# A change to a kernel

A Trainium2 kernel in Tile for eight cores. Each change is traced through the code before it is run; then its result is given, and at the end why.

## The inputs

From the reference program:

~~~python
kernel_name = 'mk_audio_tower_d1_tok_audfeat512_r4_236433'
~~~

The reference program's inputs, by name, type and shape, before any split over the cores:

~~~text
x: bfloat16 [16, 64, 750]
L0_tok_w1: bfloat16 [202, 808]
L0_tok_b1: bfloat16 [808]
L0_tok_w2: bfloat16 [808, 128]
L0_tok_b2: bfloat16 [128]
L0_attn_W_qkv: bfloat16 [128, 1536]
L0_attn_W_out: bfloat16 [512, 128]
L0_attn_b_out: bfloat16 [128]
L0_ffn_Wr: bfloat16 [128, 8]
L0_ffn_W1: bfloat16 [8, 128, 512]
L0_ffn_b1: bfloat16 [8, 512]
L0_ffn_W2: bfloat16 [8, 512, 128]
L0_ffn_b2: bfloat16 [8, 128]
~~~

## The kernel

This version passes the check below.

~~~python
import math
import ml_dtypes
import numpy as np
import concourse.bass as bass
from concourse import mybir
from concourse.kernels.custom_comms.mesh import tile_mesh_allgather_device
F32 = mybir.dt.float32
F16 = mybir.dt.float16
BF = mybir.dt.bfloat16
ALU = mybir.AluOpType
AF = mybir.ActivationFunctionType
AX = mybir.AxisListType.X
GROUPS = [list(range(8))]
TINY = 1e-9
KWAYS = 16
ROUNDS = 5
WARM = 4
FAR = 0.25
PASSES = 10
BRANCHERS = [mybir.EngineType.PE, mybir.EngineType.Activation, mybir.EngineType.DVE, mybir.EngineType.Pool, mybir.EngineType.SP]
def input_shard_spec():
    return {"x": (("core_a", "core_b", "hbm"), None, None)}
def _dft_table():
    n = np.arange(200)[:, None]
    k = np.arange(101)[None, :]
    ang = 2.0 * np.pi * ((n * k) % 200) / 200.0
    c, s = np.cos(ang), -np.sin(ang)
    s[:, 0] = 0.0
    s[:, 100] = 0.0
    full = np.stack([c, s], axis=1)
    hi = full.astype(np.float16)
    lo = (full - hi.astype(np.float64)).astype(np.float16)
    t = np.stack([hi, lo], axis=1).reshape(2, 100, 2, 2, 101)
    return np.ascontiguousarray(t.transpose(1, 0, 2, 3, 4))
def kernel(tc, ins, outs):
    nc = tc.nc
    out = outs[0]
    dft_d = nc.inline_tensor(_dft_table(), name="dft_const")
    id_d = nc.inline_tensor(np.eye(128, dtype=np.float32), name="ident_const")
    sel = np.zeros((128, 4, 128), np.float16)
    for p in range(128):
        m = (p % 64) // 2
        if m < 4:
            sel[p, m, :] = -1.0
    sel_d = nc.inline_tensor(sel, name="sel_const")
    small = np.zeros((128, 64), np.float32)
    small[:, 0] = np.arange(128) % 16 + 1
    small[:, 8:24] = np.arange(128)[:, None] % 16 == np.arange(16)[None, :]
    small[:, 24] = -0.5
    small[:, 25] = TINY
    small[:, 26] = math.e
    small[:, 27] = 0.5
    small[:, 30 : 30 + ROUNDS] = 2.0 / (KWAYS + 1.0) ** np.arange(1, ROUNDS + 1)
    small[:, 28] = np.arange(128) > 0
    small[:, 29] = np.arange(128) == 0
    zero_d = nc.inline_tensor(np.zeros((1, 4096), ml_dtypes.bfloat16), name="zero_const")
    small_d = nc.inline_tensor(small, name="small_const")
    ij = np.add.outer(np.arange(9), np.arange(9)).astype(np.float32)
    ij[0, 0] = 1e-30
    rec_d = nc.inline_tensor(np.tile((1.0 / ij).reshape(1, 81), (128, 1)).astype(np.float32), name="rec_const")
    with (
        tc.sbuf_pool(name="const", bufs=1) as cst,
        tc.sbuf_pool(name="work", bufs=2) as wk,
        tc.sbuf_pool(name="one", bufs=1) as one,
        tc.psum_pool(name="ps", bufs=1) as pp,
    ):
        def ps2(shape, dtype=F32):
            return pp.tile(shape, dtype, name="pwide", tag="pwide", bufs=2)
        def psr(shape, dtype=F32):
            return pp.tile(shape, dtype, name="prow", tag="prow", bufs=2)
        def ps1(shape, dtype=F32):
            return pp.tile(shape, dtype, name="pnarrow", tag="pnarrow", bufs=2)
        nc.scalar.preload_act_table_set("natural_log_exp_and_others")
        xt = one.tile([128, 800], BF, name="xt")
        nc.sync.dma_start(out=xt[:, 0:750], in_=ins["x"][:].rearrange("b c f -> (b c) f"))
        idf = cst.tile([128, 128], F32, name="idf")
        nc.scalar.dma_start(out=idf[:], in_=id_d[:, :])
        dft = cst.tile([100, 2, 2, 2, 101], F16, name="dft")
        nc.scalar.dma_start(out=dft[:], in_=dft_d[:])
        small = cst.tile([128, 64], F32, name="small")
        nc.scalar.dma_start(out=small[:], in_=small_d[:, :])
        w1t = cst.tile([102, 2, 808], BF, name="w1t")
        w1 = ins["L0_tok_w1"]
        nc.sync.dma_start(out=w1t[0:101, 0, :], in_=w1[0:101, :])
        nc.sync.dma_start(out=w1t[0:101, 1, :], in_=w1[101:202, :])
        nc.sync.dma_start(out=w1t[101:102, 0, :], in_=ins["L0_tok_b1"][:].unsqueeze(0))
        w2t = cst.tile([102, 8, 128], BF, name="w2t")
        nc.sync.dma_start(out=w2t[0:101, :, :], in_=ins["L0_tok_w2"][:].rearrange("(m p) d -> p m d", p=101))
        nc.sync.dma_start(out=w2t[101:102, 0, :], in_=ins["L0_tok_b2"][:].unsqueeze(0))
        wqkv = cst.tile([128, 1536], BF, name="wqkv")
        nc.sync.dma_start(out=wqkv[:], in_=ins["L0_attn_W_qkv"][:, :])
        wo = cst.tile([128, 4, 128], BF, name="wo")
        nc.sync.dma_start(out=wo[:], in_=ins["L0_attn_W_out"][:].rearrange("(m p) d -> p m d", p=128))
        rec = cst.tile([128, 81], F32, name="rec")
        nc.sync.dma_start(out=rec[:], in_=rec_d[:, :])
        sel = cst.tile([128, 4, 128], F16, name="sel")
        nc.sync.dma_start(out=sel[:], in_=sel_d[:])
        bout = cst.tile([128, 128], BF, name="bout")
        nc.sync.dma_start(out=bout[:], in_=ins["L0_attn_b_out"][:].partition_broadcast(128))
        wr = cst.tile([128, 8], BF, name="wr")
        nc.sync.dma_start(out=wr[:], in_=ins["L0_ffn_Wr"][:, :])
        wr0 = cst.tile([128, 8], BF, name="wr0")
        nc.sync.dma_start(out=wr0[:], in_=ins["L0_ffn_Wr"][0, :].partition_broadcast(128))
        fw1 = cst.tile([128, 8, 512], BF, name="fw1")
        nc.sync.dma_start(out=fw1[1:128], in_=ins["L0_ffn_W1"][:, 1:128, :].rearrange("e d f -> d e f"))
        nc.sync.dma_start(out=fw1[0:1], in_=ins["L0_ffn_b1"][:].unsqueeze(0))
        g1_0 = one.tile([128, 8, 4, 256], BF, name="g1_0")
        fw0 = g1_0[:, 0:4].rearrange("p a c t -> p (a c t)").rearrange("p (e f) -> p e f", e=8)
        nc.sync.dma_start(out=fw0[1:128], in_=ins["L0_ffn_W1"][:, 0, :].partition_broadcast(127))
        nc.sync.dma_start(out=fw0[0:1], in_=zero_d[:, :].rearrange("o (e f) -> o e f", e=8))
        fw2 = cst.tile([128, 8, 4, 128], BF, name="fw2")
        nc.sync.dma_start(out=fw2[:], in_=ins["L0_ffn_W2"][:].rearrange("e (p c) d -> p e c d", c=4))
        fb2 = cst.tile([8, 128], BF, name="fb2")
        nc.sync.dma_start(out=fb2[:], in_=ins["L0_ffn_b2"][:, :])
        nc.vector.memset(xt[:, 750:800], 0.0)
        ones_h = cst.tile([128, 128], F16, name="ones_h")
        nc.vector.memset(ones_h[:], 1.0)
        warm_in = cst.tile([128, 512], F16, name="warm_in")
        nc.vector.memset(warm_in[:], 1.0)
        def keep_warm(dst, n):
            for _ in range(n):
                nc.tensor.matmul(dst, ones_h[:], warm_in[:, 0 : dst.shape[1]], start=True, stop=True)
        idb = cst.tile([128, 128], BF, name="idb")
        nc.vector.tensor_copy(idb[:], idf[:])
        idh = cst.tile([128, 128], F16, name="idh")
        nc.vector.tensor_copy(idh[:], idf[:])
        featA = one.tile([102, 512], F16, name="featA")
        nc.gpsimd.memset(featA[:], 1.0)
        featB = one.tile([101, 512], F16, name="featB")
        h1T = one.tile([102, 8, 512], F16, name="h1T")
        nc.gpsimd.memset(h1T[:, 0, :], 1.0)
        ones_f = cst.tile([128, 128], F32, name="ones_f")
        nc.gpsimd.memset(ones_f[:], 1.0)
        t16 = [one.tile([128, 128], F16, name=f"t16_{u}") for u in range(4)]
        cnd = [one.tile([128, 8, 2, 9], F32, name=f"cnd_{u}") for u in range(4)]
        rst = cst.tile([128, 16, 9], F32, name="rst")
        nc.gpsimd.memset(rst[:], 1.0)
        nc.gpsimd.memset(rst[:, :, 0:1], 0.0)
        for u in range(4):
            nc.gpsimd.memset(t16[u][:], 0.0)
            nc.gpsimd.memset(cnd[u][:, :, 0, 0:1], -1.0)
            nc.gpsimd.memset(cnd[u][:, :, 1, 0:1], 0.0)
        nc.gpsimd.tensor_scalar_mul(w1t[0:101, 1, :], w1t[0:101, 1, :], -4.0)
        def ln_stats(src):
            st = wk.tile([128, 6], F32, name="st", tag="st", bufs=4)
            mv = wk.tile([128, 2], F32, name="mv", tag="mv", bufs=4)
            nc.vector.bn_stats(st[:], src)
            nc.vector.bn_aggr(mv[:], st[:])
            rs = wk.tile([128, 1], F32, name="rs", tag="rs", bufs=4)
            nc.gpsimd.tensor_scalar_add(rs[:], mv[:, 1:2], 1e-5)
            nc.gpsimd.tensor_tensor(rs[:], rs[:], small[:, 24:25], ALU.pow)
            return src, mv, rs
        def ln_apply(ln, dstT, room=False, ps=ps1):
            src, mv, rs = ln
            xn = wk.tile([128, 128], F16, name="xn", tag="xn", bufs=3)
            nc.vector.tensor_scalar(xn[:], src, mv[:, 0:1], rs[:], ALU.subtract, ALU.mult)
            pq = ps([128, 128], F16)
            nc.tensor.transpose(pq[:], xn[:], idh[:])
            if room:
                nc.scalar.activation(dstT, pq[:], AF.Identity, bias=small[:, 29:30], scale=small[:, 28:29])
            else:
                nc.scalar.copy(dstT, pq[:])
        hres = one.tile([128, 512], F32, name="hres")
        hatt = one.tile([128, 512], F32, name="hatt")
        far = one.tile([128, 32], F32, name="far")
        taus = one.tile([128, 32], F32, name="taus")
        xnT = one.tile([128, 512], F16, name="xnT")
        x2T = one.tile([128, 512], F16, name="x2T")
        wvT = cst.tile([128, 4, 128], BF, name="wvT")
        wvo = cst.tile([128, 2, 4, 128], F16, name="wvo")
        pdft, sqs, rs_, tt, qs = [], {}, {}, {}, {}
        def square(b):
            pd = pdft[b]
            sq = wk.tile([101, 2, 256], F32, name="sq", tag="sq")
            nc.scalar.activation(sq[:], pd[:], AF.Square, bias=small[0:101, 25:26])
            ss = wk.tile([101, 256], F32, name="ss", tag="pb")
            nc.vector.scalar_tensor_tensor(ss[:], sq[:, 0, :], 1e-18, sq[:, 1, :], ALU.max, ALU.add)
            lg = wk.tile([101, 256], F32, name="lg", tag="pa")
            nc.scalar.activation(lg[:], ss[:], AF.Ln)
            r = wk.tile([101, 256], F32, name="r", tag="r")
            nc.scalar.activation(r[:], lg[:], AF.Exp, scale=0.5)
            nc.gpsimd.tensor_copy(featA[0:101, b * 256 : b * 256 + 256], r[:])
            rs_[b] = r
        def half_angle(b):
            pd = pdft[b]
            den = wk.tile([101, 256], F32, name="den", tag="pd")
            ai = wk.tile([101, 256], F32, name="ai", tag="pc")
            nc.scalar.activation(ai[:], pd[:, 1, :], AF.Abs)
            nc.vector.tensor_tensor(den[:], ai[:], rs_[b][:], ALU.add)
            ld = wk.tile([101, 256], F32, name="ld", tag="pa")
            nc.scalar.activation(ld[:], den[:], AF.Ln)
            inv = wk.tile([101, 256], F32, name="inv", tag="pb")
            nc.scalar.activation(inv[:], ld[:], AF.Exp, scale=-1.0)
            return inv
        def tangent(b, inv):
            pd = pdft[b]
            t = wk.tile([101, 256], F32, name="t", tag="pd")
            nc.vector.scalar_tensor_tensor(t[:], pd[:, 0, :], TINY, inv[:], ALU.add, ALU.mult)
            q = wk.tile([101, 256], F32, name="q", tag="pc")
            nc.vector.tensor_scalar(q[:], pd[:, 1, :], 0.0, 0.5, ALU.is_ge, ALU.subtract)
            tt[b], qs[b] = t, q
        def angle(b):
            at = wk.tile([101, 256], F32, name="at", tag="pa")
            nc.scalar.activation(at[:], tt[b][:], AF.Arctan)
            nc.vector.scalar_tensor_tensor(featB[:, b * 256 : b * 256 + 256], at[:], math.pi / 4, qs[b][:], ALU.subtract, ALU.mult)
        def hidden(b, mh):
            cs = slice(b * 256, (b + 1) * 256)
            ph = ps2([101, 4, 256])
            for mm in range(4):
                ms = slice((mh * 4 + mm) * 101, (mh * 4 + mm + 1) * 101)
                nc.tensor.matmul(ph[:, mm, :], w1t[0:102, 0, ms], featA[:, cs], start=True, stop=False)
                nc.tensor.matmul(ph[:, mm, :], w1t[0:101, 1, ms], featB[:, cs], start=False, stop=True)
            nc.scalar.activation(h1T[0:101, mh * 4 : mh * 4 + 4, cs], ph[:], AF.Gelu)
        def embed(b):
            p2 = ps1([128, 2, 128])
            for t in range(2):
                ts_ = slice(b * 256 + t * 128, b * 256 + t * 128 + 128)
                for m in range(8):
                    k = 102 if m == 0 else 101
                    nc.tensor.matmul(p2[:, t, :], h1T[0:k, m, ts_], w2t[0:k, m, :], start=(m == 0), stop=(m == 7))
            return p2
        def norm1_stats(b, p2):
            lns = [ln_stats(p2[:, t, :]) for t in range(2)]
            nc.vector.tensor_tensor(
                hres[:, b * 256 : b * 256 + 256].rearrange("p (t d) -> p t d", t=2), p2[:],
                bout[:].unsqueeze(1).to_broadcast([128, 2, 128]), ALU.add)
            return lns
        def norm1(b, lns):
            for t in range(2):
                ln_apply(lns[t], xnT[:, b * 256 + t * 128 : b * 256 + t * 128 + 128], ps=psr)
        with tc.manual_schedule(engines={mybir.EngineType.PE, mybir.EngineType.DVE}):
            keep_warm(psr([128, 64])[:], 40)
            pt = ps1([100, 2, 4, 128], BF)
            for s in range(4):
                for kc in range(2):
                    nc.tensor.transpose(pt[:, kc, s, :], xt[:, s * 200 + kc * 100 : s * 200 + kc * 100 + 100], idb[:])
            xT = one.tile([100, 2, 2, 2, 64, 2], BF, name="xT")
            for b in range(2):
                for sh in range(2):
                    src = pt[:, :, 2 * sh : 2 * sh + 2, b * 64 : (b + 1) * 64]
                    dst = xT[:, :, b, :, :, sh]
                    if sh == 0:
                        nc.vector.tensor_copy(dst, src)
                    else:
                        nc.scalar.copy(dst, src)
            keep_warm(psr([128, 512])[:], 3)
            for b in range(2):
                pd = ps1([101, 2, 256])
                rhs = xT[:, :, b].rearrange("p k a c d -> p k (a c d)")
                for ri in range(2):
                    for i in range(4):
                        kc, hl = i // 2, i % 2
                        nc.tensor.matmul(pd[:, ri, :], dft[:, kc, hl, ri, :], rhs[:, kc, :], start=(i == 0), stop=(i == 3))
                pdft.append(pd)
            square(0)
            square(1)
            invs = [half_angle(0), half_angle(1)]
            keep_warm(psr([128, 512])[:], 9)
            pw = psr([128, 4, 128], BF)
            for m in range(4):
                nc.tensor.transpose(pw[:, m, :], wqkv[:, 1024 + m * 128 : 1152 + m * 128], idb[:])
            tangent(0, invs[0])
            nc.vector.tensor_copy(wvT[:], pw[:])
            tangent(1, invs[1])
            keep_warm(psr([128, 512])[:], 7)
            pv = ps2([128, 2, 4, 128])
            for m in range(4):
                for hf in range(2):
                    sl = slice(hf * 64, hf * 64 + 64)
                    nc.tensor.matmul(pv[:, hf, m, :], wvT[sl, m, :], wo[sl, m, :], start=True, stop=True)
            nc.vector.tensor_copy(wvo[:, 0], pv[:, 0])
            keep_warm(psr([128, 512])[:], 4)
            angle(0)
            angle(1)
            nc.vector.tensor_copy(wvo[:, 1], pv[:, 1])
            hidden(0, 0)
            hidden(0, 1)
            hidden(1, 0)
            hidden(1, 1)
            p2 = [embed(0), embed(1)]
            stats1 = [norm1_stats(b, p2[b]) for b in range(2)]
            norm1(0, stats1[0])
        w1u = cst.tile([128, 8, 512], F16, name="w1u")
        def fold(*es):
            for e in es:
                nc.gpsimd.tensor_tensor(w1u[:, e, :], fw1[:, e, :], fw0[:, e, :], ALU.subtract)
        ways_h = cst.tile([128, KWAYS], F16, name="ways_h")
        wrd = cst.tile([128, 8], F16, name="wrd")
        wrr = cst.tile([128, 128], F16, name="wrr")
        bnd = cst.tile([128, 1], F32, name="bnd")
        lgx = one.tile([128, 514], F32, name="lgx")
        def router_prep():
            nc.vector.tensor_copy(ways_h[:], small[:, 8 : 8 + KWAYS])
            nc.vector.tensor_tensor(wrd[:], wr[:], wr0[:], ALU.subtract)
            nc.vector.tensor_copy(wrr[:].rearrange("p (e k) -> p e k", k=16), wrd[:].unsqueeze(2).to_broadcast([128, 8, 16]))
            wsq = cst.tile([128, 8], F32, name="wsq")
            nc.vector.tensor_tensor(wsq[:], wr[:], wr[:], ALU.mult)
            wsr = cst.tile([128, 128], F32, name="wsr")
            nc.vector.tensor_copy(wsr[:].rearrange("p (e k) -> p e k", k=16), wsq[:].unsqueeze(2).to_broadcast([128, 8, 16]))
            return wsr
        def router_bound(wsr):
            pn = ps1([128, 1])
            nc.tensor.matmul(pn[:], wsr[:], ones_f[:, 0:1], start=True, stop=True)
            nc.vector.tensor_scalar(bnd[:], pn[:], 128.0 * 1.02, 1e-12, ALU.mult, ALU.add)
            nc.gpsimd.tensor_tensor(lgx[:, 512:513], bnd[:], small[:, 27:28], ALU.pow)
            nc.gpsimd.tensor_scalar_mul(lgx[:, 513:514], lgx[:, 512:513], -1.0)
        qT = one.tile([128, 4, 512], F16, name="qT")
        kT = one.tile([128, 4, 512], F16, name="kT")
        vp = one.tile([128, 2, 2, 8, 128], F16, name="vp")
        def att_qk(b):
            pq, pk = ps2([128, 4, 256]), ps2([128, 4, 256])
            for mp in range(2):
                for w0, p in ((0, pq), (512, pk)):
                    for m in (2 * mp, 2 * mp + 1):
                        nc.tensor.matmul(p[:, m, :], wqkv[:, w0 + m * 128 : w0 + m * 128 + 128], xnT[:, b * 256 : b * 256 + 256], start=True, stop=True)
            return pq, pk
        def att_qk_copy(b, pqk, k_engine):
            for mp in range(2):
                ms, cs = slice(2 * mp, 2 * mp + 2), slice(b * 256, b * 256 + 256)
                nc.scalar.mul(qT[:, ms, cs], pqk[0][:, ms], 0.125)
                if k_engine == "v":
                    nc.vector.tensor_copy(kT[:, ms, cs], pqk[1][:, ms])
                else:
                    nc.scalar.copy(kT[:, ms, cs], pqk[1][:, ms])
        def att_v(b):
            for t in range(2):
                pv = ps2([128, 8, 128])
                for hh in range(2):
                    nc.tensor.matmul(
                        pv[:, hh * 4 : hh * 4 + 4, :].rearrange("p a d -> p (a d)"),
                        xnT[:, b * 256 + t * 128 : b * 256 + t * 128 + 128],
                        wvo[:, hh].rearrange("p a d -> p (a d)"),
                        start=True, stop=True,
                    )
                nc.scalar.copy(vp[:, b, t], pv[:])
        class Unit:
            def __init__(self, u):
                self.u, self.b = u, u // 2
                self.c, self.t16 = cnd[u], t16[u]
                self.q, self.k = qT, kT
                self.pz = {}
            def cols(self):
                return self.queries()
            def keys(self, jt):
                return slice(self.b * 256 + jt * 128, self.b * 256 + jt * 128 + 128)
            def queries(self):
                return slice(self.u * 128, self.u * 128 + 128)
            def rows(self, r):
                mp, hf = r // 2, r % 2
                sl = slice(hf * 64, hf * 64 + 64)
                pz = psr([128, 2, 256])
                for mm in range(2):
                    m = mp * 2 + mm
                    nc.tensor.matmul(pz[:, mm, :], qT[sl, m, self.u * 128 : self.u * 128 + 128], kT[sl, m, self.b * 256 : self.b * 256 + 256], start=True, stop=True)
                self.pz[r] = pz
            def tops(self, r):
                mp, hf = r // 2, r % 2
                for mm in range(2):
                    g = hf * 4 + mp * 2 + mm
                    for a in range(2):
                        nc.vector.max(self.c[:, g, a, 1:9], self.pz[r][:, mm, a * 128 : a * 128 + 128])
            def cands(self):
                cum = wk.tile([128, 8, 2, 9], F32, name="cum", tag="cum")
                nc.vector.tensor_tensor_scan(
                    cum[:].rearrange("p g a i -> p (g a i)"), rst[:].rearrange("p g i -> p (g i)"),
                    self.c[:].rearrange("p g a i -> p (g a i)"), 0.0, ALU.mult, ALU.add)
                self.cb = wk.tile([128, 8, 81], F32, name="cb", tag="cb")
                cb4 = self.cb[:].rearrange("p g (i j) -> p g i j", j=9)
                nc.gpsimd.tensor_tensor(
                    cb4, cum[:, :, 0, :].unsqueeze(3).to_broadcast([128, 8, 9, 9]),
                    cum[:, :, 1, :].unsqueeze(2).to_broadcast([128, 8, 9, 9]), ALU.add)
                nc.gpsimd.tensor_tensor(self.cb[:], self.cb[:], rec[:].unsqueeze(1).to_broadcast([128, 8, 81]), ALU.mult)
            def start(self):
                self.tau = taus[:, self.u * 8 : self.u * 8 + 8]
                nc.vector.reduce_max(self.tau, self.cb[:], AX)
            def tau_rows(self, warm=0):
                self.tau_copy()
                self.tau_turn(warm)
            def tau_copy(self):
                view = self.t16[:].rearrange("p (h m l) -> p h m l", h=2, l=2)
                tv = self.tau.rearrange("p (h m) -> p h m", h=2)
                nc.vector.tensor_copy(view[:, :, 0:4, 0], tv)
                nc.vector.tensor_tensor(view[:, :, 0:4, 1], tv, view[:, :, 0:4, 0], ALU.subtract)
            def tau_turn(self, warm=0):
                ptau = ps1([128, 512])
                keep_warm(ptau[:, 128:512], warm)
                nc.tensor.matmul(ptau[:, 0:128], self.t16[:], idh[:], start=True, stop=True)
                self.tT = wk.tile([128, 128], F16, name="tT", tag="tT", bufs=4)
                nc.scalar.copy(self.tT[:], ptau[:, 0:128])
            def relu_pass(self, engines):
                self.aT = wk.tile([128, 2, 8, 128], F16, name="aT", tag="aT", bufs=3)
                for jt in range(2):
                    pz = ps2([128, 2, 4, 128])
                    for m in range(4):
                        for hf in range(2):
                            sl = slice(hf * 64, hf * 64 + 64)
                            nc.tensor.matmul(pz[:, hf, m, :], sel[sl, m, :], self.tT[sl, :], start=True, stop=False)
                        for hf in range(2):
                            sl = slice(hf * 64, hf * 64 + 64)
                            nc.tensor.matmul(pz[:, hf, m, :], self.k[sl, m, self.keys(jt)], self.q[sl, m, self.cols()], start=False, stop=True)
                    src = pz[:].rearrange("p h m i -> p (h m) i")
                    if engines[jt] == "a":
                        nc.scalar.activation(self.aT[:, jt], src, AF.Relu)
                    else:
                        nc.vector.tensor_scalar_max(self.aT[:, jt], src, 0.0)
            def marks(self):
                self.mk = wk.tile([128, 2, 8, 128], F16, name="mk", tag="mk")
                for jt in range(2):
                    nc.vector.tensor_single_scalar(self.mk[:, jt], self.aT[:, jt], 0.0, ALU.is_gt)
            def sums(self):
                self.psk = ps1([128, 2, 8])
                for w, src in ((0, self.aT), (1, self.mk)):
                    for g in range(8):
                        for jt in range(2):
                            nc.tensor.matmul(self.psk[:, w, g : g + 1], src[:, jt, g, :], ones_h[:, 0:1], start=(jt == 0), stop=(jt == 1))
            def newton(self, check=False):
                rk = wk.tile([128, 8], F32, name="rk", tag="rk")
                nc.vector.tensor_scalar_max(rk[:], self.psk[:, 1, :], 1.0)
                nc.vector.reciprocal(rk[:], rk[:])
                dl = wk.tile([128, 8], F32, name="dl", tag="dl")
                nc.vector.scalar_tensor_tensor(dl[:], self.psk[:, 0, :], -1.0, rk[:], ALU.add, ALU.mult)
                nc.vector.tensor_tensor(self.tau, self.tau, dl[:], ALU.add)
                if check:
                    nc.gpsimd.tensor_scalar_mul(rk[:], rk[:], FAR)
                    nc.gpsimd.tensor_tensor(far[:, self.u * 8 : self.u * 8 + 8], dl[:], rk[:], ALU.subtract)
            def values(self):
                self.po = ps1([128, 128])
                n = 0
                for jt in range(2):
                    for g in range(8):
                        nc.tensor.matmul(self.po[:], self.aT[:, jt, g, :], vp[:, self.b, jt, g, :], start=(n == 0), stop=(n == 15))
                        n += 1
            def norm(self):
                h = hatt[:, self.queries()]
                nc.vector.tensor_tensor(h, self.po[:], hres[:, self.queries()], ALU.add)
                self.ln = ln_stats(h)
            def finish(self):
                ln_apply(self.ln, x2T[:, self.queries()], True)
        class AnyUnit(Unit):
            def __init__(self, b, t):
                self.b, self.t, self.t16 = b, t, t16[0]
                self.tau = taus[:, bass.ds(b * 16 + t * 8, 8)]
                self.q = wk.tile([128, 4, 128], F16, name="qs", tag="qs")
                self.k = wk.tile([128, 4, 256], F16, name="ks", tag="ks")
                nc.scalar.copy(self.q[:], qT[:, :, self.queries()])
                nc.vector.tensor_copy(self.k[:], kT[:, :, bass.ds(b * 256, 256)])
            def keys(self, jt):
                return slice(jt * 128, jt * 128 + 128)
            def cols(self):
                return slice(0, 128)
            def queries(self):
                return bass.ds(self.b * 256 + self.t * 128, 128)
            def values(self):
                self.po = ps1([128, 128])
                for n in range(16):
                    jt, g = n // 8, n % 8
                    v = vp[:, bass.ds(self.b, 1), jt, g, :].rearrange("p o d -> p (o d)")
                    nc.tensor.matmul(self.po[:], self.aT[:, jt, g, :], v, start=(n == 0), stop=(n == 15))
        un = [Unit(u) for u in range(4)]
        ysb = one.tile([128, 8, 4, 128], BF, name="ysb")
        fw1v = w1u[:].rearrange("d e (p c) -> d e p c", c=4)
        g1 = [g1_0, {}]
        EARLY_UP, EARLY_DOWN = 4, 2
        def ffn_up(b, e):
            pf = ps2([128, 4, 256])
            for fc in range(4):
                nc.tensor.matmul(pf[:, fc, :], fw1v[:, e, :, fc], x2T[:, b * 256 : b * 256 + 256], start=True, stop=True)
            if b:
                g1[1][e] = wk.tile([128, 4, 256], BF, name="g1_1", tag="g1_1", bufs=5)
                dst = g1[1][e][:]
            else:
                dst = g1[0][:, e]
            nc.scalar.activation(dst, pf[:], AF.Gelu)
        def ffn_down(b, e, engine="a"):
            rest = ffn_down_begin(b, e)
            rest(engine)
        def ffn_down_begin(b, e):
            g = g1[1][e][:] if b else g1[0][:, e]
            py = psr([128, 2, 128])
            def token_tile(t):
                for fc in range(4):
                    nc.tensor.matmul(py[:, t, :], g[:, fc, t * 128 : t * 128 + 128], fw2[:, e, fc, :], start=(fc == 0), stop=(fc == 3))
            def rest(engine):
                token_tile(1)
                if engine:
                    down_copy(b, e, py, engine)
                return py
            token_tile(0)
            return rest
        def down_copy(b, e, py, engine):
            if engine == "a":
                nc.scalar.copy(ysb[:, e, b * 2 : b * 2 + 2], py[:])
            else:
                nc.vector.tensor_copy(ysb[:, e, b * 2 : b * 2 + 2], py[:])
        def logits(lo, hi):
            plr = ps1([128, hi - lo])
            nc.tensor.matmul(plr[:], wrr[:], x2T[:, lo:hi], start=True, stop=True)
            nc.vector.tensor_copy(lgx[:, lo:hi], plr[:])
        def at(u):
            return un[u] if 0 <= u < 4 else None
        with tc.manual_schedule(engines={mybir.EngineType.PE, mybir.EngineType.Activation, mybir.EngineType.DVE, mybir.EngineType.Pool}):
            pqk = att_qk(0)
            norm1(1, stats1[1])
            att_qk_copy(0, pqk, "v")
            for r in range(2):
                un[0].rows(r)
            un[0].tops(0)
            un[0].rows(2)
            un[0].tops(1)
            un[0].rows(3)
            att_qk_copy(1, att_qk(1), "a")
            un[0].tops(2)
            un[1].rows(0)
            un[0].tops(3)
            un[1].rows(1)
            un[0].cands()
            fold(0, 1, 2)
            att_v(0)
            un[1].tops(0)
            un[1].rows(2)
            un[1].tops(1)
            un[1].rows(3)
            att_v(1)
            un[1].tops(2)
            un[2].rows(0)
            isfar = one.tile([128, 32], F32, name="isfar")
            nfar = one.tile([128, 1], F32, name="nfar")
            anyfar = one.tile([1, 1], mybir.dt.int32, name="anyfar")
            def find_far():
                nc.vector.tensor_scalar(isfar[:], far[:], 0.0, None, ALU.is_gt, ALU.add, accum_out=nfar[:])
                pfar = ps1([1, 1])
                nc.tensor.matmul(pfar[:], nfar[:], ones_f[:, 0:1], start=True, stop=True)
                nc.vector.tensor_copy(anyfar[:], pfar[:])
            un[0].start()
            un[0].tau_rows(WARM)
            for w in range(4):
                A, B, G, C, D = at(w), at(w - 1), at(w - 2), at(w + 1), at(w + 2)
                A.relu_pass("aa")
                if w >= 2:
                    B.sums()
                    if w == 3:
                        un[0].finish()
                    B.newton(True)
                    B.tau_rows()
                    if C:
                        C.start()
                        C.tau_copy()
                    A.marks()
                    B.relu_pass("av")
                    if C:
                        C.tau_turn()
                    G.values()
                    G.norm()
                    if w == 2:
                        wsr = router_prep()
                    else:
                        router_bound(wsr)
                    continue
                if w == 0:
                    C.tops(3)
                    D.rows(1)
                    C.cands()
                    fold(3, 4)
                if B:
                    B.sums()
                if D:
                    D.tops(0)
                    D.rows(2)
                if B:
                    B.newton(True)
                    B.tau_rows()
                if D:
                    D.tops(1)
                    D.rows(3)
                A.marks()
                if B:
                    B.relu_pass("aa")
                D.tops(2)
                if w < 1:
                    un[3].rows(0)
                C.start()
                C.tau_rows(WARM)
                D.tops(3)
                if w < 1:
                    un[3].rows(1)
                D.cands()
                if w == 0:
                    fold(5, 6)
                if w == 1:
                    fold(7)
            un[3].sums()
            un[3].newton(True)
            un[3].tau_rows()
            un[1].finish()
            un[3].relu_pass("av")
            un[2].values()
            un[2].norm()
            ffn_up(0, 0)
            un[3].values()
            un[3].norm()
            ffn_up(0, 1)
            un[2].finish()
            find_far()
            ffn_up(0, 2)
            logits(0, 384)
            early = [ffn_down_begin(0, e)(None) for e in range(EARLY_DOWN)]
            flag = nc.values_load(anyfar[0:1, 0:1], engines=BRANCHERS, min_val=0, max_val=4096)
            un[3].finish()
            down_copy(0, 0, early[0], "v")
            logits(384, 512)
            down_copy(0, 1, early[1], "v")
            ffn_up(0, 3)
        with tc.If(flag > 0):
            with tc.For_i(0, 2, hint_engines=()) as lb, tc.For_i(0, 2, hint_engines=()) as lt_, tc.For_i(0, PASSES, hint_engines=()) as _:
                x = AnyUnit(lb, lt_)
                x.tau_rows()
                x.relu_pass("aa")
                x.marks()
                x.sums()
                x.newton()
                x.values()
                x.norm()
                x.finish()
            with tc.For_i(0, EARLY_UP, hint_engines=()) as e:
                pf = ps2([128, 4, 256])
                for fc in range(4):
                    nc.tensor.matmul(pf[:, fc, :], fw1v[:, bass.ds(e, 1), :, fc].rearrange("p o f -> p (o f)"), x2T[:, 0:256], start=True, stop=True)
                nc.scalar.activation(g1[0][:, bass.ds(e, 1)].rearrange("p o c t -> p (o c t)"), pf[:].rearrange("p c t -> p (c t)"), AF.Gelu)
            with tc.For_i(0, EARLY_DOWN, hint_engines=()) as e:
                py = psr([128, 2, 128])
                g = g1[0][:, bass.ds(e, 1)].rearrange("p o c t -> p (o c) t")
                for t in range(2):
                    for fc in range(4):
                        nc.tensor.matmul(py[:, t, :], g[:, fc, t * 128 : t * 128 + 128], fw2[:, bass.ds(e, 1), fc, :].rearrange("p o d -> p (o d)"), start=(fc == 0), stop=(fc == 3))
                nc.scalar.copy(ysb[:, bass.ds(e, 1), 0:2].rearrange("p o t d -> p (o t) d"), py[:])
            logits(0, 512)
        ex = one.tile([128, 514], F32, name="ex")
        with tc.collective(replica_groups=GROUPS, shared_outs=[ex[:]], sems=1) as cc:
            (recv,) = cc.sems
            inc = cc.remote_dma_broadcast_einops(ex[:], lgx[:], remote_sem=recv, rearrange="R (S k) t -> S (R k) t", sizes={"k": 16})
            cc.wait_inc(recv, inc, acquire=[ex[:]])
        lt = one.tile([128, 4, 8], F32, name="lt")
        mt = one.tile([128, 8], F32, name="mt")
        mr = one.tile([8, 1], F32, name="mr")
        md = one.tile([8, 8], F32, name="md")
        ed = one.tile([128, 4, 8], F32, name="ed")
        ms = one.tile([1, 16], F32, name="ms")
        ep = one.tile([128, 4, 8], F32, name="ep")
        def exp_begin(src, n):
            th_ = wk.tile([n, src.shape[1]], F32, name="th_", tag="th_")
            nc.scalar.activation(th_[:], src, AF.Tanh, scale=0.5)
            return th_
        def exp_end(dst, th_, n):
            dn = wk.tile([n, th_.shape[1]], F32, name="dn", tag="dn")
            nc.vector.tensor_scalar(dn[:], th_[:], -1.0, 1.0, ALU.mult, ALU.add)
            nc.vector.reciprocal(dn[:], dn[:])
            nc.vector.scalar_tensor_tensor(dst, th_[:], 1.0, dn[:], ALU.add, ALU.mult)
        sc = {}
        def token_logits():
            plt = ps1([128, 4, 8])
            for t in range(4):
                nc.tensor.matmul(plt[:, t, :], x2T[:, t * 128 : t * 128 + 128], wrd[:], start=True, stop=True)
            nc.vector.tensor_copy(lt[:], plt[:])
            nc.vector.reduce_max(mt[:], lt[:].rearrange("p t e -> p e t"), AX)
        def local_max():
            pm = ps1([8, 128])
            nc.tensor.transpose(pm[:], mt[:], idf[:])
            nc.vector.reduce_max(mr[:], pm[:], AX)
            nc.vector.tensor_scalar_mul(md[:], idf[0:8, 0:8], mr[:, 0:1])
        def numerators():
            pmb = ps1([128, 8])
            nc.tensor.matmul(pmb[:], ones_f[0:8, :], md[:], start=True, stop=True)
            nc.vector.tensor_tensor(ed[:], lt[:], pmb[:].unsqueeze(1).to_broadcast([128, 4, 8]), ALU.subtract)
            th_ = exp_begin(ed[:].rearrange("p t e -> p (t e)"), 128)
            nc.vector.tensor_copy(ms[:, 0:8], pmb[0:1, :])
            sc["local"] = th_
        def numerators_end():
            exp_end(ep[:].rearrange("p t e -> p (t e)"), sc["local"], 128)
        srch = {}
        def search_init():
            step = one.tile([128, ROUNDS], F32, name="step")
            nc.vector.tensor_scalar_mul(step[:], small[:, 30 : 30 + ROUNDS], ex[:, 512:513])
            th = wk.tile([128, 1], F32, name="th", tag="th")
            nc.vector.scalar_tensor_tensor(th[:], small[:, 0:1], step[:, 0:1], ex[:, 513:514], ALU.mult, ALU.add)
            srch.update(step=step, lo=ex[:, 513:514], th=th)
        def search_round(i, work, gap):
            step, lo = srch["step"], srch["lo"]
            jk = wk.tile([128, 512], F16, name="jk", tag="jk")
            ct = wk.tile([128, 1], F16, name="ct", tag="ct")
            with nc.allow_low_precision("counts up to 512 are exact in fp16"):
                nc.vector.tensor_scalar(jk[:], ex[:, 0:512], srch["th"][:, 0:1], None, ALU.is_ge, ALU.add, accum_out=ct[:])
            if i + 1 < ROUNDS:
                base = wk.tile([128, 1], F32, name="base", tag="base")
                nc.vector.scalar_tensor_tensor(base[:], small[:, 0:1], step[:, i + 1 : i + 2], lo, ALU.mult, ALU.add)
            gap()
            work()
            pc = ps1([128, KWAYS])
            nc.tensor.matmul(pc[:], ct[:, 0:1].to_broadcast([128, 128]), ways_h[:], start=True, stop=True)
            ge = wk.tile([128, KWAYS], F32, name="ge", tag="ge")
            ns = wk.tile([128, 1], F32, name="ns", tag="ns")
            nc.vector.tensor_scalar(ge[:], pc[:], 1023.5, None, ALU.is_ge, ALU.add, accum_out=ns[:])
            if i + 1 < ROUNDS:
                th = wk.tile([128, 1], F32, name="th", tag="th")
                nc.vector.scalar_tensor_tensor(th[:], ns[:], step[:, i : i + 1], base[:], ALU.mult, ALU.add)
                srch["th"] = th
            lo2 = wk.tile([128, 1], F32, name="lo", tag="lo")
            nc.vector.scalar_tensor_tensor(lo2[:], ns[:], step[:, i : i + 1], lo, ALU.mult, ALU.add)
            srch["lo"] = lo2[:]
        msg = one.tile([8, 16], F32, name="msg")
        def local_sums():
            sc["sums"] = ps1([1, 32])
            nc.tensor.matmul(sc["sums"][:], ones_f[:, 0:1], ep[:].rearrange("p t e -> p (t e)"), start=True, stop=True)
        def share_sums():
            nc.vector.reduce_sum(ms[:, 8:16], sc["sums"][:].rearrange("o (t e) -> o e t", e=8), AX)
            with tc.collective(replica_groups=GROUPS, shared_outs=[msg[:]], sems=1) as cc:
                (recv,) = cc.sems
                inc = cc.remote_dma_broadcast_einops(msg[:], ms[:], remote_sem=recv, repeat="R p c -> S (R p) c")
                cc.wait_inc(recv, inc, acquire=[msg[:]])
        ef = one.tile([128, 4, 8], F32, name="ef")
        gm = one.tile([8, 1], F32, name="gm")
        d = one.tile([8, 9], F32, name="d")
        sums8 = one.tile([8, 8], F32, name="sums8")
        pw_ = one.tile([8, 9], F32, name="pw_")
        sp = one.tile([8, 8], F32, name="sp")
        sm = one.tile([8, 1], F32, name="sm")
        md2 = one.tile([8, 8], F32, name="md2")
        def scale_turn():
            sc["pms"] = ps1([8, 2, 8])
            for i in range(2):
                nc.tensor.transpose(sc["pms"][:, i, :], msg[:, i * 8 : i * 8 + 8], idf[0:8, 0:8])
        def scale_exponents():
            pms = sc["pms"]
            nc.vector.reduce_max(gm[:], pms[:, 0, :], AX)
            nc.vector.tensor_scalar(d[:, 0:8], pms[:, 0, :], gm[:, 0:1], None, ALU.subtract)
            nc.vector.tensor_scalar(d[:, 8:9], mr[:], gm[:, 0:1], None, ALU.subtract)
            sc["th"] = exp_begin(d[:], 8)
            nc.vector.tensor_copy(sums8[:], pms[:, 1, :])
        def scale_total():
            exp_end(pw_[:], sc["th"], 8)
            nc.vector.tensor_tensor(sp[:], sums8[:], pw_[:, 0:8], ALU.mult)
        def scale_factors():
            nc.vector.reduce_sum(sm[:], sp[:], AX)
            nc.vector.reciprocal(sm[:], sm[:])
            nc.vector.tensor_scalar(md2[:], idf[0:8, 0:8], sm[:, 0:1], pw_[:, 8:9], ALU.mult, ALU.mult)
        def scale_numerators():
            pfb = ps1([128, 8])
            nc.tensor.matmul(pfb[:], ones_f[0:8, :], md2[:], start=True, stop=True)
            nc.vector.tensor_tensor(ef[:], ep[:], pfb[:].unsqueeze(1).to_broadcast([128, 4, 8]), ALU.mult)
        allt = one.tile([1, 8], F32, name="allt")
        def share_threshold():
            with tc.collective(replica_groups=GROUPS, shared_outs=[allt[:]], sems=1) as cc:
                (recv,) = cc.sems
                inc = cc.remote_dma_broadcast_einops(allt[:].rearrange("p (r c) -> p r c", c=1), srch["lo"][0:1, :], remote_sem=recv, repeat="R p c -> S p R c")
                cc.wait_inc(recv, inc, acquire=[allt[:]])
        wm = one.tile([128, 4, 8], F32, name="wm")
        wb = one.tile([128, 4, 8], F32, name="wb")
        wbh = one.tile([128, 4, 8], BF, name="wbh")
        wbT = one.tile([8, 4, 128], BF, name="wbT")
        mine = [one.tile([128, 2, 128], BF, name=f"mine{b}") for b in range(2)]
        every = [one.tile([128, 8, 256], BF, name=f"every{b}") for b in range(2)]
        dgs = {}
        def weights():
            pbt = ps1([128, 8])
            nc.tensor.matmul(pbt[:], ones_f[0:1, :], allt[:], start=True, stop=True)
            nc.vector.tensor_tensor(wm[:], lt[:], pbt[:].unsqueeze(1).to_broadcast([128, 4, 8]), ALU.is_ge)
            nc.vector.tensor_tensor(wb[:], wm[:], ef[:], ALU.mult)
            nc.vector.tensor_tensor(wbh[:], wm[:], ef[:], ALU.mult)
        def bias_weights():
            pbw = ps1([8, 4, 128], BF)
            for t in range(4):
                nc.tensor.transpose(pbw[:, t, :], wbh[:, t, :], idb[:])
            nc.scalar.copy(wbT[:], pbw[:])
        def diagonals(t):
            for e in (5, 0, 6, 1, 2, 7, 3, 4):
                dg = wk.tile([128, 128], BF, name="dg", tag="dg", bufs=32)
                if e == 5:
                    nc.gpsimd.tensor_scalar_mul(dg[:], idb[:], wb[:, t, e : e + 1])
                elif e > 5:
                    nc.scalar.mul(dg[:], idb[:], wb[:, t, e : e + 1])
                else:
                    nc.vector.tensor_scalar_mul(dg[:], idb[:], wb[:, t, e : e + 1])
                dgs[t, e] = dg
        def combine(b):
            pc2 = ps1([128, 2, 128])
            for t2 in range(2):
                t = b * 2 + t2
                for n, e in enumerate((0, 6, 1, 2, 7, 3, 4, 5)):
                    nc.tensor.matmul(pc2[:, t2, :], dgs[t, e][:], ysb[:, e, t, :], start=(n == 0), stop=False)
                nc.tensor.matmul(pc2[:, t2, :], wbT[:, t, :], fb2[:], start=False, stop=True)
            nc.vector.tensor_tensor(mine[b][:], pc2[:], hatt[:, b * 256 : b * 256 + 256].rearrange("p (t d) -> p t d", t=2), ALU.add)
        ups = [(0, e) for e in range(EARLY_UP, 8)] + [(1, e) for e in range(8)]
        downs = [(0, e) for e in range(EARLY_DOWN, 8)] + [(1, e) for e in range(8)]
        def up(n=1):
            for _ in range(n):
                ffn_up(*ups.pop(0))
        def down(engines):
            for engine in engines:
                ffn_down(*downs.pop(0), engine)
        halves = []
        def half_down():
            if halves:
                ffn_rest()
            else:
                halves.append(ffn_down_begin(*downs.pop(0)))
        def ffn_rest():
            if halves:
                halves.pop()("a")
        with tc.manual_schedule(engines={mybir.EngineType.PE, mybir.EngineType.Activation, mybir.EngineType.DVE}):
            token_logits()
            up()
            local_max()
            down("v")
            up()
            numerators()
            up()
            search_init()
            down("a")
            up()
            gaps = {0: numerators_end, 1: share_sums, 3: scale_exponents, 4: scale_total}
            for i in range(ROUNDS):
                search_round(i, ffn_rest, gaps.get(i, int))
                if i == 0:
                    local_sums()
                if i == 2:
                    scale_turn()
                if i == ROUNDS - 1:
                    share_threshold()
                    scale_factors()
                up()
                down("a")
                if i < ROUNDS - 1:
                    half_down()
            up()
            scale_numerators()
            down("a")
            up()
            down("a")
            up()
            weights()
            diagonals(0)
            down("a")
            bias_weights()
            diagonals(1)
            diagonals(2)
            combine(0)
            down("v" * len(downs))
            diagonals(3)
            combine(1)
        with tc.collective(replica_groups=GROUPS, shared_outs=[every[0][:], every[1][:]], sems=2) as cc:
            incs = []
            for b in range(2):
                incs.append(cc.remote_dma_broadcast_einops(
                    every[b][:], mine[b][:].rearrange("p t d -> p (t d)"), remote_sem=cc.sems[b], repeat="R p f -> S p R f"))
            for b in range(2):
                cc.wait_inc(cc.sems[b], incs[b], acquire=[every[b][:]])
        ov = out.rearrange("(r b) (p t) d -> p b r (t d)", r=8, b=2, t=2)
        for b in range(2):
            nc.sync.dma_start(out=ov[:, b, 0:4], in_=every[b][:, 0:4, :])
            nc.scalar.dma_start(out=ov[:, b, 4:8], in_=every[b][:, 4:8, :])
~~~

## The check

Each version is built for the chip and then run in the instruction-level simulator with its race detector on. The run must end, and the outputs must be finite and agree with the reference within bounds. A version can fail by a data race, a semaphore race, a deadlock, NaN or inf, wrong values, a read of memory that it has not written, or a refusal by the build. The simulator fills memory that was never written with NaN and refuses most reads of bytes that still belong to an earlier tile. Tile gives a tile its slot at its first write; tiles of one tag take their slots in the order in which the code first writes them, while other ready work may be reordered; a deadlock over slots is found when the kernel is built.

## Change 1, to the kernel above

~~~diff
--- before.py
+++ after.py
@@ -229,7 +229,7 @@
             for t in range(2):
                 ln_apply(lns[t], xnT[:, b * 256 + t * 128 : b * 256 + t * 128 + 128], ps=psr)
         with tc.manual_schedule(engines={mybir.EngineType.PE, mybir.EngineType.DVE}):
-            keep_warm(psr([128, 64])[:], 40)
+            keep_warm(psr([128, 64])[:], 72)
             pt = ps1([100, 2, 4, 128], BF)
             for s in range(4):
                 for kc in range(2):
@@ -460,17 +460,21 @@
         ysb = one.tile([128, 8, 4, 128], BF, name="ysb")
         fw1v = w1u[:].rearrange("d e (p c) -> d e p c", c=4)
         g1 = [g1_0, {}]
-        EARLY_UP, EARLY_DOWN = 4, 2
+        EARLY_UP, EARLY_DOWN = 5, 2
         def ffn_up(b, e):
+            ffn_up_begin(b, e)()
+        def ffn_up_begin(b, e):
             pf = ps2([128, 4, 256])
             for fc in range(4):
                 nc.tensor.matmul(pf[:, fc, :], fw1v[:, e, :, fc], x2T[:, b * 256 : b * 256 + 256], start=True, stop=True)
-            if b:
-                g1[1][e] = wk.tile([128, 4, 256], BF, name="g1_1", tag="g1_1", bufs=5)
-                dst = g1[1][e][:]
-            else:
-                dst = g1[0][:, e]
-            nc.scalar.activation(dst, pf[:], AF.Gelu)
+            def gelu():
+                if b:
+                    g1[1][e] = wk.tile([128, 4, 256], BF, name="g1_1", tag="g1_1", bufs=8)
+                    dst = g1[1][e][:]
+                else:
+                    dst = g1[0][:, e]
+                nc.scalar.activation(dst, pf[:], AF.Gelu)
+            return gelu
         def ffn_down(b, e, engine="a"):
             rest = ffn_down_begin(b, e)
             rest(engine)
@@ -603,13 +607,15 @@
             find_far()
             ffn_up(0, 2)
             logits(0, 384)
+            last = ffn_up_begin(0, 3)
             early = [ffn_down_begin(0, e)(None) for e in range(EARLY_DOWN)]
             flag = nc.values_load(anyfar[0:1, 0:1], engines=BRANCHERS, min_val=0, max_val=4096)
             un[3].finish()
             down_copy(0, 0, early[0], "v")
             logits(384, 512)
             down_copy(0, 1, early[1], "v")
-            ffn_up(0, 3)
+            last()
+            ffn_up(0, 4)
         with tc.If(flag > 0):
             with tc.For_i(0, 2, hint_engines=()) as lb, tc.For_i(0, 2, hint_engines=()) as lt_, tc.For_i(0, PASSES, hint_engines=()) as _:
                 x = AnyUnit(lb, lt_)
@@ -814,7 +820,7 @@
             numerators()
             up()
             search_init()
-            down("a")
+            down("v")
             up()
             gaps = {0: numerators_end, 1: share_sums, 3: scale_exponents, 4: scale_total}
             for i in range(ROUNDS):
@@ -828,14 +834,12 @@
                     scale_factors()
                 up()
                 down("a")
-                if i < ROUNDS - 1:
+                if i < 2:
+                    up()
+                elif i < ROUNDS - 1:
                     half_down()
-            up()
             scale_numerators()
-            down("a")
-            up()
-            down("a")
-            up()
+            down("vavv")
             weights()
             diagonals(0)
             down("a")
~~~

### Trace

1. The diff in order.
 - `keep_warm(psr([128, 64])[:], 72)`: 32 more matmuls into one `prow` tile.
 - `EARLY_UP` 4 to 5: alters `ups`, the early calls and the trip count of the `tc.If` up loop.
 - `ffn_up` splits into `ffn_up_begin` (a `pwide` tile and four accumulation groups) and a returned `gelu`; `g1_1` goes from `bufs=5` to 8.
 - In the unit block `last = ffn_up_begin(0, 3)` precedes the early downs, `last()` follows the second `down_copy`, and `ffn_up(0, 4)` is new.
 - The `down` after `search_init` copies on DVE.
 - Rounds 0 and 1 call `up()` in place of `half_down()`.
 - The tail becomes `scale_numerators()`, `down("vavv")`.

2. Warm-up. Each matmul has `start=True, stop=True`, writes 64 columns, reads `ones_h` and 64 columns of `warm_in`, both memset. Nobody reads the result. The next `psr` tile is the other slot. All 72 writes stay on one engine, and the Trainium skill's tensor-engine page says matmuls start and complete in program order. This hunk closes.

3. Do the queues balance? `ups` is (0,5),(0,6),(0,7) and (1,0)..(1,7): 11 entries. Calls: four before the loop, five in the loop, two from `if i < 2`: 11. None stands after the loop. `downs` is (0,2)..(0,7) and (1,0)..(1,7): 14. Calls: two before the loop, five in it, half downs at i=2 and i=3 make nine, "vavv" thirteen, the "a" after `diagonals(0)` fourteen. `"v" * len(downs)` is then empty. No pop hits an empty list and no expert is left out.

4. Does any down precede its up?
 - Before the loop: up(0,5), down(0,2), up(0,6), up(0,7), down(0,3), up(1,0).
 - i=0: up(1,1), down(0,4), up(1,2).
 - i=1: up(1,3), down(0,5), up(1,4).
 - i=2: up(1,5), down(0,6), half of (0,7).
 - i=3: rest of (0,7), up(1,6), down(1,0), half of (1,1).
 - i=4: rest of (1,1), up(1,7), down(1,2).
 - Tail: (1,3) v, (1,4) a, (1,5) v, (1,6) v, then (1,7) a.

 (0,2), (0,3) and (0,4) have their gelu in the early block. Every `g1[1][e]` lookup finds a key, because `ffn_up` calls the returned gelu at once.

5. Half downs. At i=0, 1 and 2 `ffn_rest` finds `halves` empty and does nothing. At i=2 `half_down` appends (0,7); round 3's `work()` pops it. At i=3 it appends (1,1); round 4 pops it. Neither is left open. While one is open, the gap, `pc` and search tiles use `pnarrow`, so the half-filled `prow` tile is not blocked behind another `prow` request.

6. Slots of `g1_1`. Eight tiles are made for b=1 and there are eight slots, so no write waits for a down. With the old five, up(1,5) would have waited for down(1,0), which now comes a round later on PE: i=2 against i=3. Would that matter? PE would run on and up(1,6) could hit a full `pwide` pair ahead of down(1,0). The `bufs=8` removes the question.

7. Space. Three more slots of 4*256*2 = 2048 bytes add 6144 per partition. Large tiles in bytes: `const` has `fw1`, `fw2`, `w1u` at 8192 each, `w1t` 3232, `wqkv` 3072, `w2t` and `wvo` 2048, the rest small: about 45,000. `one` has `g1_0` 16384, `h1T`, `vp`, `ysb` 8192 each, `every` 8192, `qT` and `kT` 4096 each, the rest about 23,000: about 80,300. `work` has `aT` 12288, `mk` 8192, `dg` 8192, `g1_1` now 16384, `cb` 5184, `sq` 4096, five 2048-byte spectrum pairs, `ks` and `qs` 6144, the rest about 6,000: about 76,700. The sum is near 202,000 against about 208 KiB usable (by the skill's SBUF page). The margin is near 11 KB; padding some 120 tags to 32 bytes costs under 4 KB. It fits.

8. PSUM is unchanged: `pwide` two tiles of two banks, `prow` two banks, `pnarrow` two banks, eight in all.

9. Early block: could holding `pf` of (0,3) across the branch load deadlock? `pwide` order is (0,0), (0,1), (0,2), (0,3), (0,4). (0,3) needs the slot of (0,1), whose gelu is earlier on ACT. (0,4) needs the slot of (0,2), whose gelu is also earlier. Between `last` and `last()` no other `ps2` is requested: the early downs take `psr`, `un[3].finish()` and `logits(384, 512)` take `ps1`. ACT order is gelu(0,2), the flag load, the `x2T` copy, gelu(0,3), gelu(0,4). PE's (0,4) waits for its slot on gelu(0,2), the first of these. No cycle.

10. Operands of the early ups. They read `x2T[:, 0:256]`, written by `un[0].finish()` and `un[1].finish()`, both earlier in the block. `w1u` expert 3 and 4 come from `fold(3, 4)` at w=0. `g1_0[:, 0:4]` is also `fw0`; does gelu(0,3) overwrite it while a fold reads? All folds are issued by w=1 and the access is on the same tile, so Tile orders the write after the reads. Expert 4 lies past `fw0`.

11. Fallback path. If the flag is set, `x2T` is rewritten and everything already derived must be redone. `For_i(0, EARLY_UP)` now covers 0..4, so (0,4) is recomputed; the down loop covers 0 and 1, the only copied rows of `ysb`. Expert 2 onwards are downed after the branch. The delayed `last()` is still inside the block before `tc.If`, so no stale gelu lands after the recomputation.

12. DVE copy after `search_init`. On DVE this copy stands behind `search_init`, which needs `ex` from the remote broadcast. PE's down(0,3) holds a `prow` slot until then; the following up takes `pwide`. Does the broadcast need anything later? It sends `lgx`, complete before the block. Down(0,4) takes the other `prow` slot and follows round 0, which needs `ex` anyway. Nothing loops back.

13. Tail. "v" copies write `ysb[:, e, 2:4]`, fp32 PSUM to bf16 SBUF, legal for DVE. They stand on DVE before `weights()`, which waits for `allt`; that collective was issued at i=4 from `srch["lo"]`, already computed. Each copy is written before the next reuse of its `prow` slot, and Tile makes that reuse wait for it. `scale_numerators` keeps its `pnarrow` position after round 4's `pc`. `combine(0)` reads b=0 rows, done by round 3; `combine(1)` follows down(1,7).

14. PSUM groups: each `pf` bank holds two sequential complete groups, and each `py` bank finishes token tile 0 before tile 1 starts, so a `start` clear never meets an open group. The bank reader waits for the whole tile's writers.

15. Weighing: no fault emerged. The riskiest new access is `pf` of (0,3), read late by `last()`; `ffn_up(0, 4)` coming only after it, with (0,2)'s slot already draining, closes that. For (0,4), the fallback's `For_i(0, EARLY_UP...)` closes staleness. The forecast is that the version passes.

Verdict before the run: it passes the check (chance of passing: 91 in 100).

### Result

The version passed the check.

## Why change 1 passed

A near version deadlocked:

~~~text
concourse.bass_interp.DeadlockException: Deadlock detected!
Tile g1_1_1842 (needed by I-1843, InstActivation from kernel.py::476) is waiting for a slot of tag 'g1_1' (without tag= or offset=, a tile's tag is its name) of pool 'work' (bufs=5); all of that tag's slots are held by g1_1_1731, g1_1_1758, g1_1_1775, g1_1_1801, g1_1_1818.
Tile prow_1891 (needed by I-1892, InstMatmult from kernel.py::486) is waiting for a slot of tag 'prow' (without tag= or offset=, a tile's tag is its name) of pool 'ps' (bufs=2); all of that tag's slots are held by prow_1844, prow_1854.
If the tiles on a line above must be live at the same time, raise bufs= for their tag or give some of them another tag.
[cut]
~~~

From that version to this one:

~~~diff
--- before.py
+++ after.py
@@ -470,5 +470,5 @@
             def gelu():
                 if b:
-                    g1[1][e] = wk.tile([128, 4, 256], BF, name="g1_1", tag="g1_1", bufs=5)
+                    g1[1][e] = wk.tile([128, 4, 256], BF, name="g1_1", tag="g1_1", bufs=8)
                     dst = g1[1][e][:]
                 else:
~~~

The easiest place to break was the `g1_1` ring, kept right by `bufs=8`. With `up()` replacing the half downs in rounds 0 and 1, b=1 gelus 0 to 4 are issued by the end of round 1, yet `down(1,0)`, the first reader, comes only in round 3. The sixth gelu, (1,5), falls in round 2. Eight slots hold all eight tiles, so no gelu waits for a down.

With `bufs=5` the near version's gelu I-1843, likely (1,5), waits for a slot held by five tiles, likely (1,0) to (1,4). Behind it on ACT's manual order stand the "a" copies of (0,6) and (0,7), likely `prow_1844` and `prow_1854`. Those copies would free the two `prow` slots. `prow_1891`, likely `down(1,0)`, waits for one of them, and only that down can free (1,0)'s `g1_1` slot. The cycle is closed: the message names the two waits, and the order on ACT that joins them comes from the code.

The rule comes from the code and the message: on a fixed order, a tag needs enough slots that no write waits for a reader which itself waits behind that write. The kernel before the change managed with five because `down(1,0)` ran in round 2 and up(1,5) only after the loop.

On a chip. No chip run of this version is shown, and a pass in the simulator leaves that open.

The trace in hindsight. Step 6 decided it: eight tiles, eight slots, and its i=2 against i=3 count is right. Its mechanism for five slots is false: "up(1,6) could hit a full `pwide` pair ahead of down(1,0)". At that point only (1,5) holds a `pwide` slot, since gelu(1,4) has run, so up(1,6) gets the other; the printed message (which is cut) names `prow`, full because the ACT copies of (0,6) and (0,7) sit behind gelu(1,5). Step 15 names `pf` of (0,3) as the riskiest access; the near run shows the tighter place was `g1_1`. Step 5 gives a wrong reason for a right conclusion: the search tiles such as `jk` and `ct` are SBUF tiles of `wk`, the gaps of rounds 3 and 4 request no PSUM tile, and `pc` is first written after `work()` has closed the half, so no PSUM tile at all is requested while a half is open. The pop counts, 11 and 14, and the added 6144 bytes recount correctly. The pass settles the doubts on space and on slots for this build. The fallback branch of step 11 is not shown to have run.

To carry over. When a change moves producers ahead of their consumers under a fixed engine order, count the live tiles of each tag at every write, and check whether the reader that frees a slot needs another tag whose release is queued behind that write.
